# A change to a kernel

A Trainium2 kernel in raw Bass. Each change is traced through the code before it is run; then its result is given, and at the end why.

## The inputs

From the reference program:

~~~python
kernel_name = 'mk_adaln_d2_jaxref_r8_0b6299'
~~~

The reference program's inputs, by name, type and shape:

~~~text
L0_attn_x: float32 [2, 1024, 256]
L0_attn_Wq: float32 [256, 256]
L0_attn_bq: float32 [256]
L0_attn_Wk: float32 [256, 256]
L0_attn_bk: float32 [256]
L0_attn_Wv: float32 [256, 256]
L0_attn_bv: float32 [256]
L0_attn_Wo: float32 [256, 256]
L0_attn_bo: float32 [256]
L0_ffn_Wg: float32 [256, 8]
L0_ffn_w1: float32 [8, 256, 896]
L0_ffn_w3: float32 [8, 256, 896]
L0_ffn_w2: float32 [8, 896, 256]
L0_c: float32 [2, 256]
L0_wmod: float32 [256, 1536]
L1_attn_Wq: float32 [256, 256]
L1_attn_Wk: float32 [256, 256]
L1_attn_Wv: float32 [256, 256]
L1_attn_Wo: float32 [256, 256]
L1_attn_gamma: float32 [16]
L1_attn_beta: float32 [16]
L1_ffn_gate_w: float32 [4, 16, 256]
L1_ffn_expert_w: float32 [4, 16, 256, 256]
L1_c: float32 [2, 256]
L1_wmod: float32 [256, 1536]
~~~

## The kernel

This version passes the check below. Parts that the changes do not touch are left out, as marked.

~~~python
from contextlib import ExitStack
import concourse.bass as bass
from concourse import mybir
F32 = mybir.dt.float32
F32R = mybir.dt.float32r
BF16 = mybir.dt.bfloat16
U32 = mybir.dt.uint32
I32 = mybir.dt.int32
ALU = mybir.AluOpType
ACT = mybir.ActivationFunctionType
AX_X = mybir.AxisListType.X
P = 128
D = 256
KC = D // P
B = 2
S = 1024
TB = S // P
T = B * TB
HN = 16
HD = D // HN
NQ = 4
# ... lines 22 to 30 left out
SLOT_ROWS = E0 * REGION + 1024
# ... lines 32 to 36 left out
STK = 64
MH, ML = 48, 49
# ... lines 39 to 43 left out
class Tally:
    def __init__(self, sem):
        self.sem, self.n, self.at = sem, 0, {}
    def plan(self, label, k=1):
        self.n += k
        self.at[label] = self.n
    def wait(self, eng, label):
        eng.wait_ge(self.sem, self.at[label])
def adaln_kernel(nc, x, cT0, wmod0, wqkv0, bqkv0, wo0, bo0, wg, w1, w3, w2,
                 cT1, wmod1, wqkv1, wo1, gamma, beta, gw1, ew1, consts, out):
    ctx = ExitStack()
    with ctx:
        def sem(name):
            return ctx.enter_context(nc.semaphore(name))
        def tally(name):
            return Tally(sem(name))
# ... lines 60 to 62 left out
        slot_mem = nc.dram_tensor("slot_mem", [SLOT_ROWS, D], F32, kind="Internal").ap()
        qk_mem = nc.dram_tensor("qk_mem", [B, 2, 2, P, 2, S], F32, kind="Internal").ap()
# ... lines 65 to 78 left out
        BLK = sb("BLK", [P, 56], F32)
# ... lines 80 to 82 left out
        Q = sb("Q", [P, HN // 2, S], F32R, sa)
        K = [sb("KA", [P, HN // 2, S], F32R, sa), sb("KB", [P, HN // 2, S], F32R, sa)]
        V = sb("V", [P, TB, HN, HD + 1], F32, sa)
        PR = sb("PR", [P, 2, 4, S], F32, sa)
# ... lines 87 to 94 left out
        OT = sb("OT", [P, S], F32, sa)
        ON = sb("ON", [P, TB, D], F32, sa)
        GB = sb("GB", [P, 2, HD], F32, sa)
# ... lines 98 to 102 left out
        MR = sb("MR", [P, 2, 2 * TB * HN], F32, sa)
# ... lines 104 to 112 left out
        sb("BELOW", [P, 3 * (HN // 2) * S + TB * HN * (HD + 1) + 2 * 4 * S], F32, sh)
        HATS = sb("HATS", [P, 4, D], F32, sh)
        sh.close()
        BELOW_W = 3 * (HN // 2) * S + TB * HN * (HD + 1) + 2 * 4 * S + 2 * 2 * KC * P
        sh = ExitStack()
        sb("BELOW2", [P, 3 * (HN // 2) * S + TB * HN * (HD + 1)], F32, sh)
        STGR = sb("STGR", [P, 2, 2, S], F32R, sh)
        HTR = sb("HTR", [P, 2, KC, S], F32R, sh)
# ... lines 121 to 124 left out
        STG = {what: [STGR[:, a, n, :] for n in range(2)] for a, what in enumerate("qk")}
# ... lines 126 to 131 left out
        MR1 = sb("MR1", [P, 2, 2 * TB * HN], F32, sh)
        sh.close()
        MSQ, RK = [[m[:, n, :].rearrange("p (t w h) -> p t w h", t=TB, w=2) for m in (MR, MR1)] for n in range(2)]
        def v_kept(t):
            return VR[:, t // 4, t // 2 % 2, t % 2 * D:t % 2 * D + D].rearrange("p (h c) -> p h c", h=HN)
        zero_rows = OT[:, 0:2 * D]
        no_slots = MR[:, :, :].rearrange("p a b -> p (a b)")
        TABLE = ON[:, :, :].rearrange("p (a t) d -> p a (t d)", a=2)
        VALL = V[:, :, :, :].rearrange("p t h c -> p (t h c)")
        ANGLES = [VALL[:, n * S:n * S + S] for n in range(2)]
        TURN = MOD[:, 0, 0:P]
        BQ = BLK[:, 0:4]
# ... lines 144 to 148 left out
        HG = sb("HG", [P, 2, KC, P], F32, sf)
# ... lines 150 to 198 left out
        G0 = Q[:, 2:6, :].bitcast(F32).rearrange("p h (a c d) -> p (h a) c d", a=2, c=2)
# ... lines 200 to 208 left out
        XH = sb("XH", [P, KC, T * P], F32R, sg)
# ... lines 210 to 229 left out
        UNITS = [(L, b) for L in range(2) for b in range(B)]
        GROUPS = B * NQ
        LAST_ST = ("st", GROUPS - 1, TB - 1, 3)
        LAST_PV = ("pv", GROUPS - 1, TB - 1, 1)
        UNIT_PARTS = [(c, what, h) for c, what in ((0, "q"), (0, "k"), (1, "q"), (1, "k")) for h in range(2)]
# ... lines 235 to 258 left out
        stg_hi = tally("stg_hi")
        stg_lo = tally("stg_lo")
        sq_ready = tally("sq_ready")
# ... lines 262 to 271 stand in the diff
        tr_done = tally("tr_done")
        ht_hi = tally("ht_hi")
# ... lines 274 to 279 stand in the diff
        angle_tr = sem("angle_tr")
        table = sem("table")
        raw_ready = tally("raw_ready")
# ... lines 283 to 312 left out
        zero_t = sem("zero_t")
# ... lines 314 to 362 left out
        for n in range(4):
            mod_w.plan(n, 16)
            mod_mm.plan(n, B)
            mod_ready.plan((n, "rows"), 2 * B if n % 2 else 2)
            for b in range(B):
                mod_ready.plan((n, b))
        for L in range(2):
# ... lines 370 to 385 left out
        for L, b in UNITS:
# ... lines 387 to 393 left out
            for u in UNIT_PARTS:
                for what in (qk_mm, stg_hi, stg_lo) + ((sq_ready, sum_mm) if L else (raw_ready, rot_mm, turned, y_ready)):
                    what.plan((L, b) + u)
# ... lines 397 to 406 stand in the diff
                return [(0, w)]
            return [(0, 384), (384, 256)] if w == 640 else [(0, 512), (512, w - 512)]
        COVER = 13
        PV_AT = (((1, 2), (1, 3)), ((1, 3), (1, 3)))
        OTR_AT = (((7, 1), (4, 2)), ((6, 0), (3, 0)))
        TAIL_AT = ({"move": (-6, 1), "ont": (1, 2), "low": (1, 3), "prj": (2, 1), "gate": (2, 3), "add": (3, 1)},
                   {"move": (-6, 1), "ont": (0, 2), "low": (0, 3), "prj": (1, 1), "gate": (1, 3), "add": (2, 1)})
        def steps(L):
# ... lines 415 to 422 left out
            for g in range(GROUPS + 1):
                for n in range(TB * 4):
# ... lines 425 to 431 left out
                    for c, (late, at) in enumerate(PV_AT[L]):
# ... lines 433 to 435 left out
                    for half in range(2):
                        if (k, j) == OTR_AT[L][half] and 0 <= g - half < GROUPS:
                            seq.append(("otr", g - half, half))
                    for what, (late, at) in TAIL_AT[L].items():
                        t = (g - NQ) * TB + k - late
# ... lines 441 to 448 left out
        def tile_v(t):
            return PS[:, (4, 5, 0, 1)[t % 4], 0:D]
        def tile_transposed(use, t):
# ... lines 452 to 460 stand in the diff
            def __init__(self):
                self.pe = self.act = self.dve = self.pool = self.rows = 0.0
                self.free, self.done = {}, {}
# ... lines 464 to 494 left out
        for L in range(2):
# ... lines 496 to 498 left out
            for st in FIRST_MAXES if L == 0 else ():
# ... lines 500 to 506 left out
            for st in STEPS[L]:
# ... lines 508 to 510 left out
                if st[0] == "max":
                    for c, (c0, w) in enumerate(max_chunks(st[2])):
# ... lines 513 to 517 left out
                        plan.rows = plan.read_by_dve(banks, ready, 0.14 + 0.00107 * w)
                elif st[0] == "msc":
                    plan.done[st] = plan.read_by_dve((), plan.rows, 0.9)
# ... lines 521 to 530 left out
                elif st[0] == "st":
# ... lines 532 to 535 left out
                    _, g, k, j = st
                    banks = plan.choose(wide if k < 4 else narrow)
                    take(key, banks, reader, key)
                    w = S - k * P
# ... lines 540 to 546 left out
                elif st[0] == "pv":
                    pv_done.plan(key)
                    _, g, k, c = st
# ... lines 550 to 572 left out
                elif st[0] == "low":
                    ont.plan((L, 0, st[1]))
                    plan.done[st] = plan.read_by_dve((bank[(L, 0, "ont", st[1])],), plan.done[("ont", st[1])], 0.42)
                elif st[0] == "prj":
# ... lines 577 to 580 left out
                    plan.done[st] = plan.products(banks, 0.8, plan.done[("low", t)])
# ... lines 582 to 588 left out
            b = B - 1
# ... lines 590 to 608 left out
        def between(first):
            slots = [[] for _ in range(2 * T + 2)]
# ... lines 611 to 633 left out
        def scale_tile(eng, use, t, h, done):
            b = ((0 if use[0] == "F" else use[2] * TB) + t) // TB
            done(eng.tensor_tensor(h, h, MOD[:, b, D:2 * D], ALU.mult))
# ... lines 637 to 639 left out
        class Links:
            def __init__(self, eng, sem_):
                self.eng, self.sem, self.n = eng, sem_, 0
            def __call__(self, ins):
                self.n += 1
                ins.then_inc(self.sem, 1)
# ... lines 646 to 654 stand in the diff
            def load(eng, part):
# ... lines 656 to 668 stand in the diff
                return PS[:, bank[key], k * P - 512:512]
            return PS[:, bank[key]:bank[key] + 2, :].rearrange("p a c -> p (a c)")[:, k * P:S]
        block = ctx.enter_context(nc.Block())
        @block.sync
        def _(sp):
# ... lines 674 to 676 left out
            def attention_loads(L):
# ... lines 678 to 686 left out
                    sp.dma_start(BQ[:, :], bqkv0[0:1, 0:2 * D].rearrange("a (n p) -> p (a n)", p=P),
                                 allow_slow_non_contiguous=True).then_inc(w_load.sem, 16)
                else:
# ... lines 690 to 710 stand in the diff
                    continue
                g, key = st[1], (0, 0) + st
                scratch = max_rows[g, :, :]
# ... lines 714 to 716 left out
                for j in range(4):
                    row = STK * (j % 2) + MH
                    sp.dma_start(Q[row:row + 2, 2 * (g % NQ) + j // 2, :].bitcast(F32),
                                 scratch[16 * j:16 * j + 16, :].rearrange("(h i) q -> h (i q)", h=2)
                                 ).then_inc(m_rows.sem, 16)
                for c in range(max(1, ZEROINGS * g // GROUPS), ZEROINGS * (g + 1) // GROUPS):
                    sp.dma_start(zrows[c], no_slots).then_inc(zeroed, 16)
# ... lines 724 to 726 left out
            for n, w in enumerate((w1, w3, w2)):
                sp.dma_start(raw_weights(n).rearrange("p (k n) -> p k n", k=HC if n == 2 else KC),
                             w[0].rearrange("(k p) n -> p k n", p=P)).then_inc(wr_load[n], 16)
            for n, w in enumerate((w1, w3, w2)):
# ... lines 731 to 735 left out
            def slot_rows(s):
                sp.dma_start(XT[:, s % 2, :], slot_mem[bass.ds(slot_at(s), SLOT), :]).then_inc(xs_load[s % 2], 16)
# ... lines 738 to 741 left out
            for s in range(SLOTS):
# ... lines 743 to 745 left out
                row = slot_at(s)
                sp.wait_ge(y_evac, s + 1)
                sp.dma_start(slot_mem[bass.ds(row, SLOT), :], YO[:, s % 2, :]).then_inc(y_out[s % 2], 16)
# ... lines 749 to 778 left out
        def _(pool):
            link = Links(pool, pool_chain)
            def ffn_shifts(n, tile_of, tiles=range(T)):
                use = ("F", n)
                mod_ready.wait(pool, (2 * n + 1, "rows"))
# ... lines 784 to 786 left out
            def rotate_columns(b):
                def low(n):
                    c, what, h = UNIT_PARTS[n]
                    cols = slice(512 * h, 512 * h + 512)
                    stg_hi.wait(pool, (0, b, c, what, h))
                    raw = STG[what][1][:, cols]
                    pool.tensor_tensor(raw, raw.bitcast(F32), STG[what][0][:, cols].bitcast(F32),
                                       ALU.subtract).then_inc(stg_lo.sem, 1)
                for n, (c, what, h) in enumerate(UNIT_PARTS):
                    cols = slice(512 * h, 512 * h + 512)
# ... lines 797 to 807 stand in the diff
                        pv_done.wait(pool, (L, 0, "pv", NQ - 1, t, 1))
                        if t == 0:
                            v_ready.wait(pool, (L, 1, TB - 1))
                        ins = pool.tensor_copy(V[:, t, :, 0:HD], v_kept(t))
                        if L:
                            ins = pool.tensor_copy(V[:, t, :, HD:HD + 1], RK[1][:, t, 1, :, None])
# ... lines 814 to 819 left out
                    _, g, k, j = st
                    key = (L, b) + st
                    if loads.get(g):
# ... lines 823 to 826 left out
                        loads[g].pop(0)(pool)
# ... lines 828 to 830 left out
                                       pattern=[[1, P]], channel_multiplier=-1).then_inc(p_mask.sem, 1)
                b = B - 1
                for t in range(TB):
# ... lines 834 to 842 stand in the diff
            for b in range(B):
                rotate_columns(b)
            mask(0, 0)
# ... lines 846 to 850 left out
            def next_raw(p, n):
# ... lines 852 to 858 left out
                src = (w1, w3, w2)[n][bass.ds(expert_at[p + 1], 1), :, :].rearrange("a (k p) n -> p (a k) n", p=P)
                pool.dma_start(raw_weights(n).rearrange("p (k n) -> p k n", k=HC if n == 2 else KC), src).then_inc(wr_next[n], 16)
# ... lines 861 to 863 left out
            for t in range(T):
                pool.wait_ge(idx_ready, t // TB + 1)
                for c in range(2):
                    pool.indirect_dma_start(slot_mem[:, :], bass.IndirectOffsetOnAxis(ap=IX[:, c, t:t + 1], axis=0),
                                            HF[:, t, :], None).then_inc(scattered, 16)
            pool.wait_ge(idx_ready, 4)
            for p in range(1, E0):
# ... lines 871 to 874 left out
                for n in range(3):
                    if p >= 2:
# ... lines 877 to 883 left out
                        hi, _ = split_weights(n, p % 2)
# ... lines 885 to 889 left out
            for t in range(T):
                if t >= GDEEP:
                    pool.wait_ge(g_used, t - GDEEP + 1)
                for c in range(2):
                    pool.indirect_dma_start(G0[:, t % GDEEP, c, :], None, slot_mem[:, :],
# ... lines 895 to 897 left out
            for c in range(2):
                pool.memset(Q[:, 4 * c:4 * c + 4, :].bitcast(F32), 0.0).then_inc(q_zero, 1)
# ... lines 900 to 916 left out
        def _(act):
# ... lines 918 to 931 left out
            def hat(use, t, h):
                if t >= 2 and use == ("F", 1):
                    tr_done.wait(act, (use, t - 2))
                act.activation(h, X[:, t, :], ACT.Identity, bias=SM[:, 4, t:t + 1],
                               scale=SM[:, 2, t:t + 1]).then_inc(x_hat.sem, 1)
            def transposed_hi(use, t):
                tr_done.wait(act, (use, t))
                if use == ("F", 0):
                    if t >= 2:
                        act.wait_ge(lg_mm, t - 1)
                    dst = HG[:, t % 2, :, :]
                else:
                    dst = XH[:, :, t * P:(t + 1) * P]
                act.activation(dst, tile_transposed(use, t).rearrange("p (k c) -> p k c", k=KC),
                               ACT.Copy).then_inc(ht_hi.sem, 1)
            def normalised_columns(L, b):
# ... lines 948 to 952 left out
                for t in range(TB):
# ... lines 954 to 956 left out
                    act.activation(HAT[t % 4], X[:, x_tile, :], ACT.Identity, bias=SM[:, 4, x_tile:x_tile + 1],
                                   scale=SM[:, 2, x_tile:x_tile + 1]).then_inc(xn_ready.sem, 1)
                for h in range(2):
                    for k in range(KC):
                        cols = slice(512 * h, 512 * h + 512)
                        ht_raw.wait(act, (L, b, h, k))
                        act.activation(HTT[0][:, k, cols], HTW[:, k, cols], ACT.Copy).then_inc(htt_hi.sem, 1)
            def rotate_columns(b):
                normalised_columns(0, b)
                def high(n):
                    c, what, h = UNIT_PARTS[n]
                    cols = slice(512 * h, 512 * h + 512)
                    y_ready.wait(act, (0, b, c, what, h))
                    act.activation(STG[what][0][:, cols], STG[what][1][:, cols].bitcast(F32), ACT.Copy).then_inc(stg_hi.sem, 1)
                for n, (c, what, h) in enumerate(UNIT_PARTS):
# ... lines 972 to 985 stand in the diff
                    v_mm.wait(act, (0, b, t))
                    act.activation(v_kept(t) if b else V[:, t, :, 0:HD], tile_v(t).rearrange("p (h c) -> p h c", h=HN),
                                   ACT.Copy).then_inc(v_ready.sem, 1)
            def project_columns(L, b):
                normalised_columns(L, b)
                for n, (c, what, h) in enumerate(UNIT_PARTS):
# ... lines 992 to 998 stand in the diff
                    if n >= 4:
                        sum_mm.wait(act, (L, b) + UNIT_PARTS[n - 4])
                    act.activation(SQR[:, n % 4, :], src, ACT.Square, bias=BC[:, 0:1]).then_inc(sq_ready.sem, 1)
# ... lines 1002 to 1009 left out
            def attend(L, b):
                for st in STEPS[L]:
# ... lines 1012 to 1014 left out
                    if st[0] == "st" and not on_vector(L, st):
                        _, g, k, j = st
# ... lines 1017 to 1021 left out
                        src = scores_of(key, k)
                        act.activation(PR[:, k % 2, j, k * P:S], src, ACT.Exp if L == 0 else ACT.Square,
                                       scale=1.0 if L else 0.25).then_inc(p_act.sem, 1)
                    if st[0] == "pv" and st[2] == 4 * st[3] + 3:
                        _, g, k, c = st
                        pv_done.wait(act, key)
                        if g:
                            o_tr.wait(act, (L, b, "otr", g - 1, c))
# ... lines 1030 to 1035 stand in the diff
            for n in range(2):
                act.activation(TABLE[:, n, :], PS[:, (0, 6)[n]:(2, 8)[n], :].rearrange("p a c -> p (a c)"), ACT.Copy).then_inc(table, 1)
            for b in range(B):
                rotate_columns(b)
# ... lines 1040 to 1079 left out
            act.wait_ge(zero_t, 2)
            for t in range(T):
# ... lines 1082 to 1087 left out
                act.activation(K[t % 2][:, t // 2, :].rearrange("p (a c) -> p a c", a=2),
                               zero_rows[:, None, :].to_broadcast([P, 2, 2 * D]), ACT.Copy)
            for b in range(B):
# ... lines 1091 to 1124 left out
                    run_between(l, {"hi": lambda t: layer_input_hi(l, t), "evac": lambda c: gate_evac(l + 1, c),
                                    "exp": lambda c: gate_exp_(l + 1, c)})
        @block.vector
        def _(dve):
# ... lines 1129 to 1134 stand in the diff
            dve.memset(MP[:, :, :, :], -BIG).then_inc(cvt, 1)
            dve.wait_ge(loaded, 48)
            dve.tensor_copy(IDB[:, :], ident).then_inc(cvt, 1)
            dve.tensor_copy(MQB[:, :], CST[:, C_MQ:C_MQ + P]).then_inc(cvt, 1)
            dve.tensor_copy(BE[:, :], CST[:, C_BE:C_BE + P]).then_inc(cvt, 1)
            dve.wait_ge(silu_c, 1)
            def spread(L):
                dve.tensor_copy(CB[:, :, :, :].rearrange("p k b c -> p (k b) c"),
                                CS[:, L, :, :].rearrange("p k b -> p (k b)")[:, :, None].to_broadcast([P, KC * B, P])
# ... lines 1144 to 1146 left out
            def modulation_rows(n):
                mod_mm.wait(dve, n)
                if n % 2 == 0:
                    src = PS[:, 3, 256:264].rearrange("p (w k b) -> p w k b", w=2, k=KC)
                    dve.tensor_copy(MODT[:, 0, :, :], src[:, 0, :, :]).then_inc(mod_ready.sem, 1)
                    dve.tensor_scalar(MODT[:, 1, :, :], src[:, 1, :, :], 1.0, None, ALU.add).then_inc(mod_ready.sem, 1)
                for b in range(B if n % 2 else 0):
                    src = modulation_of(b)
                    dve.tensor_copy(MOD[:, b, 0:D], src[:, 0:D]).then_inc(mod_ready.sem, 1)
                    dve.tensor_scalar(MOD[:, b, D:2 * D], src[:, D:2 * D], 1.0, None, ALU.add).then_inc(mod_ready.sem, 1)
                mod_ready.wait(dve, (n, "rows"))
            def modulation_gate(n, batches=range(B)):
# ... lines 1159 to 1167 left out
            def fold_feature_map():
                w_load.wait(dve, 1)
                heads = {k: wraw[:, k, 0:2 * D].rearrange("p (h c) -> p h c", c=HD) for k in range(KC)}
                for k in range(KC):
                    link(dve.tensor_tensor(heads[k], heads[k], GB[:, 0, None, :].to_broadcast([P, 2 * HN, HD]), ALU.mult))
                    link(dve.tensor_reduce(FS[:, k, :], heads[k], AX_X, ALU.add))
                    dve.scalar_tensor_tensor(out=heads[k], in0=FS[:, k, :, None].to_broadcast([P, 2 * HN, HD]), scalar=-1.0 / HD,
                                             in1=heads[k], op0=ALU.mult, op1=ALU.add).then_inc(w_folded, 1)
                link(dve.memset(BLK[:, :], 0.0))
                dve.tensor_reduce(BLK[:, 24:32], ident.rearrange("p (h c) -> p h c", c=HD), AX_X, ALU.add)
                link(dve.tensor_reduce(BC[:, 1:2], GB[:, 1, :], AX_X, ALU.add))
                link(dve.tensor_scalar(BC[:, 1:2], BC[:, 1:2], -1.0 / HD, None, ALU.mult))
                link(dve.tensor_scalar(GB[:, 1, :], GB[:, 1, :], BC[:, 1:2], None, ALU.add))
                link(dve.tensor_reduce(FS[:, 2, 0:HD], ident.rearrange("p (h c) -> p c h", c=HD), AX_X, ALU.add))
                link(dve.tensor_tensor(FS[:, 3, 0:HD], FS[:, 2, 0:HD], GB[:, 1, :], ALU.mult))
                dve.tensor_reduce(BC[:, 0:1], FS[:, 3, 0:HD], AX_X, ALU.add).then_inc(w_folded, 1)
            def low_weights(L):
# ... lines 1185 to 1187 left out
                for dst, raw in ((BZ, braw), (BOZ, boraw)) if L == 0 else ():
                    dve.scalar_tensor_tensor(out=dst[0:2, :], in0=dst[0:2, :].bitcast(F32), scalar=CST[0:2, C_SC:C_SC + 1],
# ... lines 1190 to 1215 left out
            def normalised_columns(L, b):
                if b == 0:
                    mod_mm.wait(dve, 2 * L)
                for h in range(2):
                    cols = slice(512 * h, 512 * h + 512)
                    xn_tr.wait(dve, (L, b, 4 * h + 3))
                    for k in range(KC):
                        dve.tensor_scalar(HTW[:, k, cols], PS[:, (6, 4)[h] + k, :], MODT[:, 1, k, b:b + 1],
                                          MODT[:, 0, k, b:b + 1], ALU.mult, ALU.add).then_inc(ht_raw.sem, 1)
                    for k in range(KC):
                        htt_hi.wait(dve, (L, b, h, k))
                        dve.tensor_tensor(HTT[1][:, k, cols], HTW[:, k, cols], HTT[0][:, k, cols],
                                          ALU.subtract).then_inc(htt_lo.sem, 1)
            def project_columns(L, b):
                normalised_columns(L, b)
                for n, (c, what, h) in enumerate(UNIT_PARTS):
                    u = (L, b, c, what, h)
                    sq_ready.wait(dve, u)
                    cols = slice(512 * h, 512 * h + 512)
                    dve.scalar_tensor_tensor(out=STG[what][1][:, cols], in0=PS[:, n % 4, :], scalar=BC[:, 0:1],
                                             in1=STG[what][0][:, cols].bitcast(F32), op0=ALU.add, op1=ALU.subtract).then_inc(stg_lo.sem, 1)
                sum_mm.wait(dve, (L, b) + UNIT_PARTS[-1])
                dve.tensor_copy(SUMS, PS[0:32, 6:8, :].rearrange("p a c -> p (a c)")).then_inc(sums_out.sem, 1)
                sums_tr.wait(dve, (L, b))
                link(dve.tensor_scalar(MSQ[b], PS[:, 6, 0:2 * TB * HN].rearrange("p (t w h) -> p t w h", t=TB, w=2),
                                       1.0 / HD, LN_EPS, ALU.mult, ALU.add))
                link(dve.reciprocal(RK[b], MSQ[b]))
                if b == 0:
                    dve.tensor_copy(V[:, :, :, HD:HD + 1].rearrange("p t h a -> p t (h a)"), RK[b][:, :, 1, :])
                dve.tensor_scalar(MSQ[b], MSQ[b], Z_EPS * HD, None, ALU.mult).then_inc(rk_ready.sem, 1)
                for t in range(TB):
                    v_mm.wait(dve, (L, b, t))
                    dve.tensor_tensor(v_kept(t) if b else V[:, t, :, 0:HD],
                                      PS[:, (4, 5, 0, 1)[t % 4], 0:D].rearrange("p (h c) -> p h c", h=HN),
                                      RK[b][:, t, 1, :, None].to_broadcast([P, HN, HD]), ALU.mult).then_inc(v_ready.sem, 1)
            def maxima(L, b, st):
                _, g, i, j = st
                for c, (c0, w) in enumerate(max_chunks(i)):
# ... lines 1254 to 1257 left out
            def rotate_columns(b):
                normalised_columns(0, b)
                def rotate(n):
                    c, what, h = UNIT_PARTS[n]
                    u, cols = (0, b, c, what, h), slice(512 * h, 512 * h + 512)
                    swapped, raw = PS[:, 2 + n % 2, :], STG[what][1][:, cols].bitcast(F32)
                    rot_mm.wait(dve, u)
                    link(dve.tensor_tensor(swapped, swapped, TABLE[:, 1, cols], ALU.mult))
# ... lines 1266 to 1269 left out
                for n in range(len(UNIT_PARTS)):
# ... lines 1271 to 1274 left out
                rotate(len(UNIT_PARTS) - 1)
# ... lines 1276 to 1282 left out
            def output_gate(L, b, t, src):
# ... lines 1284 to 1286 left out
                dve.tensor_tensor(GT2[:, t % 2, :], src, MOD[:, b, 2 * D:3 * D], ALU.mult).then_inc(gated.sem, 1)
            def attend(L, b):
                last_max = (L, b) + FIRST_MAXES[-1] + (1,)
                for st in STEPS[L]:
# ... lines 1291 to 1309 left out
                    if st[0] == "low":
# ... lines 1311 to 1313 left out
                    if st[0] == "st" and on_vector(L, st):
                        _, g, k, j = st
# ... lines 1316 to 1320 left out
                        src = scores_of(key, k)
                        dst = PR[:, k % 2, j, k * P:S]
                        link(dve.tensor_copy(dst, src))
                        dve.tensor_tensor(dst, src, dst, ALU.mult).then_inc(p_dve.sem, 1)
                    if st[0] == "otr":
                        _, g, half = st
                        o_tr.wait(dve, key)
                        if g or half:
                            on_ready.wait(dve, (L, b, "otr") + ((g, 0) if half else (g - 1, 1)))
                        if g == NQ:
                            on_tr.wait(dve, (L, 0, 4 * half + 3))
                        src = PS[:, bank[key], :].rearrange("p (t j c) -> p t j c", t=4, j=4)
# ... lines 1333 to 1339 left out
                        cols = slice(64 * (g % NQ), 64 * (g % NQ) + 64)
# ... lines 1341 to 1353 left out
            for n, at in enumerate((C_COS, C_SIN)):
                dve.tensor_copy(ANGLES[n].rearrange("p (t h c) -> p t h c", t=TB, h=8),
                                CST[:, at:at + TB * HD].rearrange("p (t c) -> p t c", c=HD)[:, :, None, :]
                                .to_broadcast([P, TB, 8, HD])).then_inc(angles, 1)
# ... lines 1358 to 1389 left out
            def choose(b):
                dve.wait_ge(lg_mm, (b + 1) * TB)
                half = slice(b * TB, (b + 1) * TB)
# ... lines 1393 to 1401 left out
                dve.tensor_tensor(MM[:, half, :], RP[:, half, 0:E0], LG[:, half, 0:E0], ALU.not_equal).then_inc(route_in, 1)
# ... lines 1403 to 1408 left out
            def place(b):
                half = slice(b * TB, (b + 1) * TB)
# ... lines 1411 to 1420 left out
                dve.tensor_copy(IX[:, :, half], PF[:, :, half]).then_inc(idx_ready, 1)
# ... lines 1422 to 1484 left out
            def hidden_low(s, h):
                dve.wait_ge(hd_hi, s * 2 + h + 1)
                c0, w = HALF[h]
                chunks = slice(c0 // P, (c0 + w) // P)
# ... lines 1489 to 1508 left out
            dve.memset(zero_rows, 0.0).then_inc(zero_t, 1)
# ... lines 1510 to 1529 left out
            for b in range(B):
# ... lines 1531 to 1534 left out
            def gate_top(l, c):
                gt_tr.wait(dve, (l, c))
                tiles = slice(4 * c, 4 * c + 4)
# ... lines 1538 to 1542 left out
                dve.tensor_tensor(EX[:, tiles, :], LGT[:, tiles, :], M8[:, tiles, 0:1].to_broadcast([P, 4, E1]),
# ... lines 1544 to 1548 left out
            def gate_weights(l, c):
                gt_exp.wait(dve, (l, c))
                tiles = slice(4 * c, 4 * c + 4)
# ... lines 1552 to 1555 left out
                link(dve.tensor_tensor(weights, weights, SU[:, 1, tiles, None].to_broadcast([P, 4, E1]), ALU.mult))
# ... lines 1557 to 1610 left out
        def _(pe):
# ... lines 1612 to 1614 left out
            def exact(out_, pairs, first=True, last=True):
                for n, (a, w) in enumerate(pairs):
# ... lines 1617 to 1619 left out
            def modulation(n, batches=range(B)):
# ... lines 1621 to 1623 left out
                for b in batches:
                    for c, (c0, width) in enumerate(((0, 512), (512, 256))):
# ... lines 1626 to 1642 left out
            def free(key):
                for reader, label in bank_free[key]:
                    reader.wait(pe, label)
# ... lines 1646 to 1653 stand in the diff
                    last = c0 + w == (i + 1) * P
                    ins = pe.matmul(PS[:, to, 0:w], Q[:, pair, i * P:(i + 1) * P], keys[:, pair, c0:c0 + w],
                                    start=True, stop=not last, skip_group_check=True)
# ... lines 1657 to 1671 left out
            def columns_of(L, b, n, to):
                c, what, h = UNIT_PARTS[n]
                at = "qk".index(what) * D + c * P
                cols, tokens = slice(at, at + P), slice(512 * h, 512 * h + 512)
                for k in range(KC):
                    htt_lo.wait(pe, (L, b, h, k))
                exact(to, [(w[:, k, cols], x[:, k, tokens]) for k in range(KC)
                           for w, x in ((WH, HTT[0]), (WL, HTT[0]), (WH, HTT[1]))]).then_inc(qk_mm.sem, 1)
            def v_rows(L, b, t):
                tokens = slice(t * P, (t + 1) * P)
# ... lines 1682 to 1685 left out
            def rotate_columns(b):
                normalised_columns(0, b)
                def swap(n):
                    c, what, h = UNIT_PARTS[n]
                    raw_ready.wait(pe, (0, b, c, what, h))
                    if n >= 2 or b:
                        y_ready.wait(pe, (0, b) + UNIT_PARTS[n - 2] if n >= 2 else (0, b - 1) + UNIT_PARTS[n + 6])
                    pe.matmul(PS[:, 2 + n % 2, :], TURN, STG[what][1][:, 512 * h:512 * h + 512].bitcast(F32),
                              start=True, stop=True).then_inc(rot_mm.sem, 1)
                for n in range(len(UNIT_PARTS)):
                    if n >= 2:
                        raw_ready.wait(pe, (0, b) + UNIT_PARTS[n - 2])
# ... lines 1698 to 1704 left out
                swap(len(UNIT_PARTS) - 1)
# ... lines 1706 to 1711 left out
                if b == B - 1:
                    v_ready.wait(pe, (0, b, TB - 1))
            def project_columns(L, b):
                normalised_columns(L, b)
                def square_sums(n):
                    c, what, h = UNIT_PARTS[n]
                    sq_ready.wait(pe, (L, b) + UNIT_PARTS[n])
                    kind = 2 * "qk".index(what) + c
                    ins = pe.matmul(PS[0:32, 6 + h, :], BLK[:, 24 - 8 * kind:56 - 8 * kind], SQR[:, n % 4, :], start=n < 2, stop=n >= 6,
                                    skip_group_check=True)
                    ins.then_inc(sum_mm.sem, 1)
                for n in range(len(UNIT_PARTS)):
                    if n == 0 and b:
                        v_ready.wait(pe, (L, b - 1, TB - 1))
                    if n >= 4:
                        stg_lo.wait(pe, (L, b) + UNIT_PARTS[n - 4])
                        sq_ready.wait(pe, (L, b) + UNIT_PARTS[n - 4])
# ... lines 1729 to 1733 left out
                for n in (4, 5):
                    stg_lo.wait(pe, (L, b) + UNIT_PARTS[n])
# ... lines 1736 to 1744 left out
                if b == B - 1:
# ... lines 1746 to 1751 left out
            def output_product(L, b, t, dst):
                if L == 0:
                    exact(dst, [(BE[:, :], BOZ[:, :])], last=False)
                exact(dst, [(a[:, t % 2, k, :], w[:, k, :]) for k in range(KC)
                            for a, w in ((HTH, WOH), (HTH, WOL), (HTL, WOH))], first=L == 1).then_inc(pr_done.sem, 1)
# ... lines 1757 to 1764 stand in the diff
                        output_transposes_of(L, 0, t)
                    if st[0] == "prj":
                        t = st[1]
# ... lines 1768 to 1777 left out
                    elif st[0] == "st":
                        _, g, k, j = st
# ... lines 1780 to 1782 left out
                        pair, keys = 2 * (g % NQ) + j // 2, K[j % 2]
                        for c in range(2):
# ... lines 1785 to 1788 left out
                            ins = pe.matmul(PS[:, to, lo - 512 * c:512], keys[:, pair, k * P:(k + 1) * P], Q[:, pair, lo:hi],
                                            start=True, stop=True)
                        ins.then_inc(st_done.sem, 1)
                    elif st[0] == "pv":
                        _, g, k, c = st
                        p_mask.wait(pe, (L, b, "st", g, k, 3))
                        if g >= NQ:
# ... lines 1796 to 1799 left out
                        for j in range(4):
                            ins = pe.matmul(PS[32 * j:32 * j + HD + 1, 4 + c, lo - 512 * c:512], V[:, k, 4 * (g % NQ) + j, :],
# ... lines 1802 to 1804 left out
                    elif st[0] == "otr":
                        _, g, half = st
                        free(key)
                        o_evac.wait(pe, (L, b, "pv", g, 4 * half + 3, half))
                        for a in range(4):
                            t = 4 * half + a
# ... lines 1811 to 1813 left out
                b = B - 1
# ... lines 1815 to 1834 left out
            for b in range(B):
# ... lines 1836 to 1849 left out
            for b in range(B):
                pe.wait_ge(route_in, b + 1)
                half = slice(b * TB * E0, (b + 1) * TB * E0)
                pe.matmul(PS[:, 6 + b, 64:64 + TB * E0], CST[:, C_TRI:C_TRI + P], chosen[:, half], start=True, stop=True)
                pe.matmul(PS[:, 6 + b, 128:128 + TB * E0], CST[:, C_ONE:C_ONE + P], chosen[:, half],
# ... lines 1855 to 1868 left out
            def slot_up(s, moving, ready):
                pe.wait_ge(xs_lo, s + 1)
                pe.wait_ge(up_ready, ready)
                for h, (c0, w) in enumerate(HALF):
# ... lines 1873 to 1879 left out
            def hidden_transposes(s):
                if s:
                    pe.wait_ge(hd_lo, 2 * s)
                for h, (c0, w) in enumerate(HALF):
# ... lines 1884 to 1915 left out
            for b in range(B):
# ... lines 1917 to 1919 left out
            def gate_logits(l, c):
# ... lines 1921 to 1927 left out
                cols = slice(c * 512, (c + 1) * 512)
                exact(PS[:, 6, :], [(g[:, l, k, :], r[:, k, cols]) for k in range(KC)
# ... lines 1930 to 1938 left out
            def product(n, par, t):
                pe.wait_ge(ev_b, n * T + (t + T - 3))
                cols = slice(t * P, (t + 1) * P)
                exact(PS[:, 2 + t % 4, :], [(r[:, k, cols], w[:, par, k, :, :].rearrange("p e m -> p (e m)"))
# ... lines 1943 to 2029 left out
~~~

## The check

Each version is built for the chip and then run in the instruction-level simulator with its race detector on. The run must end, and the outputs must be finite and agree with the reference within bounds. A version can fail by a data race, a semaphore race, a deadlock, NaN or inf, wrong values, a read of memory that it has not written, or a refusal by the build. The simulator fills memory that was never written with NaN and refuses most reads of bytes that still belong to an earlier tile.

## Change 1, to the kernel above

~~~diff
--- before.py
+++ after.py
@@ -262,10 +262,10 @@
         sum_mm = tally("sum_mm")
         rk_ready = tally("rk_ready")
         v_mm = tally("v_mm")
-        stg_out = {what: tally(f"stg_out_{what}") for what in "qk"}
+        stg_out = {(what, h): tally(f"stg_out_{what}{h}") for what in "qk" for h in range(2)}
         sums_out = tally("sums_out")
         sums_tr = tally("sums_tr")
-        qk_rows = [[tally(f"qk_rows{b}_{n}") for n in range(2)] for b in range(B)]
+        qk_rows = [[tally(f"qk_rows{b}_{g}") for g in range(NQ)] for b in range(B)]
         x_hat = tally("x_hat")
         scaled = tally("scaled")
         h_ready = tally("h_ready")
@@ -274,6 +274,7 @@
         ht_lo = tally("ht_lo")
         v_ready = tally("v_ready")
         v_moved = tally("v_moved")
+        rows_side = sem("rows_side")
         rows_init = sem("rows_init")
         ones_init = sem("ones_init")
         angles = sem("angles")
@@ -397,10 +398,12 @@
             if L:
                 for what in (rk_ready, sums_out, sums_tr):
                     what.plan((L, b))
+            for g in range(NQ):
+                qk_rows[b][g].plan((L, b), 16 * (14 if (L, b) == (0, 1) else 12))
             for c in range(2):
-                qk_rows[b][c].plan((L, b), 16 * (14 if (L, b) == (0, 1) else 12))
                 for what in "qk":
-                    stg_out[what].plan((L, b, c), 16)
+                    for h in range(2):
+                        stg_out[what, h].plan((L, b, c), 16)
         def max_chunks(i):
             w = (i + 1) * P
             if w <= 512:
@@ -452,9 +455,9 @@
             return PS[:, t % transposes_in_flight(use), 0:D]
         FIRST_MAXES = [("max", 0, i, j) for i in range(TB) for j in range(4)]
         def maxes_beside_unit(n):
-            return FIRST_MAXES[4 * n - 8:4 * n - 4] if n >= 2 else []
+            return FIRST_MAXES[4 * n - 16:4 * n - 12] if n >= 4 else []
         def maxes_beside_v(t):
-            return FIRST_MAXES[24 + t:25 + t]
+            return FIRST_MAXES[16 + 2 * t:18 + 2 * t]
         bank, bank_free, last_reader = {}, {}, {}
         class Forecast:
             HOP, FREE = 0.17, 0.06
@@ -646,9 +649,10 @@
                 self.eng.wait_ge(self.sem, self.n)
         def staging_free(eng, L, b):
             for what in "qk":
-                stg_out[what].wait(eng, (L, B - 1, 1))
+                for h in range(2):
+                    stg_out[what, h].wait(eng, (L, B - 1, 1))
             v_mm.wait(eng, (L, B - 1, TB - 1))
-        def stacked_rows(L, b, c):
+        def stacked_rows(L, b, g):
             order = [(what, h, n) for what in "qk" for h in range(2) for n in range(3)]
             if (L, b) == (0, 1):
                 order = [("none", h, 0) for h in range(2)] + order
@@ -656,13 +660,14 @@
                 what, h, r = part
                 if what == "none":
                     row = STK * h + MH
-                    return eng.dma_start(Q[row:row + 2, 4 * c:4 * c + 4, :].bitcast(F32), slot_mem[0:8 * S // D, :].rearrange(
-                        "(p n a) d -> p n (a d)", p=2, n=4)).then_inc(qk_rows[b][c].sem, 16)
-                stg_out[what].wait(eng, (L, b, c))
-                src = qk_mem[b, c, "qk".index(what)].rearrange("(p h d) n s -> h n d p s", p=4, h=2)
-                dst = (Q if what == "q" else K[h])[STK * h + HD * r:STK * h + HD * r + HD, 4 * c:4 * c + 4, :].bitcast(F32)
+                    return eng.dma_start(Q[row:row + 2, 2 * g:2 * g + 2, :].bitcast(F32), slot_mem[0:4 * S // D, :].rearrange(
+                        "(p n a) d -> p n (a d)", p=2, n=2)).then_inc(qk_rows[b][g].sem, 16)
+                for half in range(2):
+                    stg_out[what, half].wait(eng, (L, b, g // 2))
+                src = qk_mem[b, g // 2, "qk".index(what)].rearrange("(g p h d) n s -> g h n d p s", g=2, p=2, h=2)
+                dst = (Q if what == "q" else K[h])[STK * h + HD * r:STK * h + HD * r + HD, 2 * g:2 * g + 2, :].bitcast(F32)
                 n = r // 2 if what == "q" else r % 2
-                return eng.dma_start(dst, src[h, n]).then_inc(qk_rows[b][c].sem, 16)
+                return eng.dma_start(dst, src[g % 2, h, n]).then_inc(qk_rows[b][g].sem, 16)
             return [(lambda eng, part=part: load(eng, part)) for part in order]
         def scores_of(key, k):
             if k >= 4:
@@ -690,21 +695,25 @@
                     sp.dma_start(GB[:, 0, :], gamma).then_inc(w_load.sem, 16)
                     sp.dma_start(GB[:, 1, :], beta).then_inc(w_load.sem, 16)
             attention_loads(0)
-            def staged_out(L, b, c, what):
-                stg_lo.wait(sp, (L, b, c, what, 1))
-                sp.dma_start(qk_mem[b, c, "qk".index(what)],
-                             STGR[:, "qk".index(what), :, :].bitcast(F32)).then_inc(stg_out[what].sem, 16)
+            def staged_out(L, b, c):
+                for what in "qk":
+                    for h in range(2):
+                        cols = slice(512 * h, 512 * h + 512)
+                        stg_lo.wait(sp, (L, b, c, what, h))
+                        sp.dma_start(qk_mem[b, c, "qk".index(what), :, :, cols],
+                                     STGR[:, "qk".index(what), :, cols].bitcast(F32)).then_inc(stg_out[what, h].sem, 16)
             def staged_batches(L):
-                for b in range(B):
-                    for c in range(2):
-                        staged_out(L, b, c, "q")
-                        staged_out(L, b, c, "k")
-                    for load in stacked_rows(L, 0, b):
+                staged_out(L, 0, 0)
+                staged_out(L, 0, 1)
+                for g in range(NQ):
+                    for load in stacked_rows(L, 0, g):
                         load(sp)
+                    if g < 2:
+                        staged_out(L, 1, g)
             sp.wait_ge(zero_t, 1)
             zrows = slot_mem.rearrange("(c p r) d -> c p (r d)", p=P, r=2)
             sp.dma_start(zrows[0], no_slots).then_inc(zero_first, 16)
-            sp.wait_ge(rows_init, 5)
+            sp.wait_ge(rows_init, 3)
             staged_batches(0)
             for st in STEPS[0]:
                 if st[0] != "ms":
@@ -797,11 +806,12 @@
                     raw = STG[what][1][:, cols].bitcast(F32)
                     rot_mm.wait(pool, (0, b, c, what, h))
                     pool.tensor_tensor(raw, raw, TABLE[:, 0, cols], ALU.mult).then_inc(turned.sem, 1)
-                    if n:
+                    if n % 4:
                         low(n - 1)
-                low(len(UNIT_PARTS) - 1)
+                    if n % 4 == 3:
+                        low(n)
             def mask(L, b):
-                loads = {2: stacked_rows(L, 1, 0), 4: stacked_rows(L, 1, 1)}
+                loads = {g + 1: stacked_rows(L, 1, g) for g in range(NQ)}
                 for st in STEPS[L]:
                     if st[0] == "move":
                         t = st[1]
@@ -834,9 +844,6 @@
                     gated.wait(pool, (L, b, t))
                     tile = X[:, b * TB + t, :]
                     pool.tensor_tensor(tile, tile, GT2[:, t % 2, :], ALU.add).then_inc(x_new.sem, 1)
-            for n, (rows, value) in enumerate(((K[0][0:STK], 1.0), (K[0][STK:P], 0.0), (Q, 0.0), (K[1][0:STK], 0.0), (K[1][STK:P], 1.0))):
-                pool.memset(rows[:, :, :].bitcast(F32), value).then_inc(rows_init, 1)
-                pool.wait_ge(rows_init, n + 1)
             pool.wait_ge(angle_tr, 2)
             pool.memset(V[:, :, :, HD:HD + 1], 1.0).then_inc(ones_init, 1)
             pool.wait_ge(table, 2)
@@ -972,14 +979,15 @@
                     u = (0, b, c, what, h)
                     qk_mm.wait(act, u)
                     if c or b:
-                        stg_out[what].wait(act, (0, b, 0) if c else (0, b - 1, 1))
+                        stg_out[what, h].wait(act, (0, b, 0) if c else (0, b - 1, 1))
                     kind = 2 * "qk".index(what) + c
                     act.activation(STG[what][1][:, 512 * h:512 * h + 512].bitcast(F32), PS[:, n % 2, :], ACT.Identity,
                                    bias=BQ[:, kind:kind + 1]).then_inc(raw_ready.sem, 1)
-                    if n >= 2:
+                    if n % 4 >= 2:
                         high(n - 2)
-                high(6)
-                high(7)
+                    if n % 4 == 3:
+                        high(n - 1)
+                        high(n)
                 if b == 0:
                     act.wait_ge(ones_init, 1)
                 for t in range(TB):
@@ -992,7 +1000,7 @@
                     u = (L, b, c, what, h)
                     qk_mm.wait(act, u)
                     if c or b:
-                        stg_out[what].wait(act, (L, b, 0) if c else (L, b - 1, 1))
+                        stg_out[what, h].wait(act, (L, b, 0) if c else (L, b - 1, 1))
                     src = PS[:, n % 4, :]
                     act.activation(STG[what][0][:, 512 * h:512 * h + 512], src, ACT.Identity,
                                    bias=BC[:, 0:1]).then_inc(stg_hi.sem, 1)
@@ -1030,6 +1038,11 @@
                         act.activation(OT[:, 512 * c:512 * c + 512], PS[:, 4 + c, :], ACT.Copy).then_inc(o_evac.sem, 1)
                 for t in range(TB):
                     output_high(L, B - 1, t)
+            act.wait_ge(rows_side, 4)
+            act.wait_ge(zero_t, 1)
+            for n, rows in enumerate((Q, K[0], K[1])):
+                act.activation(rows[:, :, :], no_slots[:, None, 0:1].to_broadcast([P, HN // 2, S]), ACT.Identity,
+                               bias=(BLK[:, 4 + n:5 + n] if n else 0.0)).then_inc(rows_init, 1)
             act.wait_ge(cvt, 5)
             high_weights(0)
             act.wait_ge(angle_tr, 2)
@@ -1129,6 +1142,9 @@
             link = Links(dve, chain)
             dve.sem_inc(ev_b, T)
             dve.memset(no_slots, 0.0).then_inc(zero_t, 1)
+            for h in range(2):
+                dve.memset(BLK[STK * h:STK * h + STK, 5 + h:6 + h], 1.0).then_inc(rows_side, 1)
+                dve.memset(BLK[STK * h:STK * h + STK, 6 - h:7 - h], 0.0).then_inc(rows_side, 1)
             dve.memset(PS[:, 4:6, :], 0.0).then_inc(psum_zero, 1)
             dve.memset(BZ[:, :].bitcast(F32), 0.0).then_inc(cvt, 1)
             dve.memset(BOZ[:, :].bitcast(F32), 0.0).then_inc(cvt, 1)
@@ -1646,8 +1662,8 @@
             def max_products(L, b, st):
                 _, g, i, j = st
                 pair, keys = 2 * (g % NQ) + j // 2, K[j % 2]
-                if (i, j) == (0, 0) and g % 2 == 0:
-                    qk_rows[g // NQ][g % NQ // 2].wait(pe, (L, g // NQ))
+                if (i, j) == (0, 0):
+                    qk_rows[g // NQ][g % NQ].wait(pe, (L, g // NQ))
                 for c, (c0, w) in enumerate(max_chunks(i)):
                     free((L, b) + st + (c,))
                     to = bank[(L, b) + st + (c,)]
@@ -1757,8 +1773,8 @@
             def attend(L, b):
                 for st in STEPS[L]:
                     key = (L, b) + st
-                    if L == 1 and st[0] == "st" and st[2:] == (0, 0) and st[1] % 2 == 0:
-                        qk_rows[st[1] // NQ][st[1] % NQ // 2].wait(pe, (L, st[1] // NQ))
+                    if L == 1 and st[0] == "st" and st[2:] == (0, 0):
+                        qk_rows[st[1] // NQ][st[1] % NQ].wait(pe, (L, st[1] // NQ))
                     if st[0] == "ont":
                         t = st[1]
                         on_ready.wait(pe, (L, b, "otr", NQ - 1, t // 4))
~~~

### Trace

1. The hunks in order:
- `stg_out` goes from 2 to 4 semaphores, `qk_rows` from 4 to 8, and `rows_side` is new.
- The plans follow: 12 or 14 loads per (b, g), and one `stg_out` increment of 16 per (L, b, c) for each (what, h).
- `maxes_beside_unit` and `maxes_beside_v` split the 32 first maxima differently.
- `staging_free` waits on four `stg_out` semaphores. `stacked_rows` takes a group and writes pairs 2g..2g+1.
- `staged_out` sends column halves, and `staged_batches` is reordered.
- `rows_init` falls from 5 to 3.
- Pool's `low` order changes, its loads move to groups 1..4, and its Q/K memsets go.
- ScalarE's `high` order changes, and it now fills Q, K[0] and K[1].
- VectorE writes BLK columns 5 and 6.
- TensorE waits for rows at every group.

2. Does the new fill give the old values? The old one set K[0] to 1 on partitions 0..63 and 0 on 64..127, K[1] to the opposite, and Q to 0. With h=0, `BLK[0:64, 5:6]` is 1 and `BLK[0:64, 6:7]` is 0. With h=1, `BLK[64:128, 6:7]` is 1 and `BLK[64:128, 5:6]` is 0. The bias is `BLK[:, 4+n:5+n]`: n=1 takes column 5 for K[0], n=2 takes column 6 for K[1], and Q gets 0.0. The input is element 0 of `no_slots`, zeroed by `dve.memset(no_slots, 0.0).then_inc(zero_t, 1)`. Identity of 0 plus bias gives the old values.

3. Are those reads ordered? ScalarE waits for `rows_side >= 4`, which is exactly the four memsets, and for `zero_t >= 1`, the first of that semaphore's increments. The second, after `memset(zero_rows)`, comes much later on VectorE's queue. The BQ DMA writes columns 0..3, apart from 5 and 6. The later `memset(BLK[:, :], 0.0)` sits in `fold_feature_map`, whose call is not printed. Its whole-tile write already had to follow ScalarE's BQ bias reads, and the new bias reads precede those on the same queue. Lines 144-148 are left out. Operands are legal: `[P,1,1]` broadcasts to `[P,8,1024]`, partitions start at 0 or 64, and the bias is a `[P,1]` fp32.

4. Who waited on the removed Pool memsets? The printed consumer is sync, now `rows_init >= 3`, matching three increments. Each comes on its activation's completion, so three cover all of Q and both K tiles. Pool's remaining start keeps `angle_tr`, `ones_init` and `table`. ScalarE's `rows_side` wait depends only on VectorE's first instructions, which wait for nothing in the printed lines, so no cycle opens with `silu_c` or `cvt`.

5. Shapes of a load, g=3. `qk_mem[b, 1, x]` is [128,2,1024], and 128 = g2·p2·h2·d16. `src[1, h, n]` is [16,2,1024]. The destination `2*g:2*g+2` is pairs 6..7 on 16 partitions, the same shape. The old pair was 4c+p4 with p4=2(g%2)+p, which equals 2g+p. For g=0 it is pairs 0..1. The `none` load takes 4·1024/256 = 16 rows, 4096 floats, against 2·2·1024 in Q. `zrows[0]` covers 256 rows, so the source stays inside zeroed DRAM. Its wait on `zero_first` lies in unprinted lines.

6. Can two DMAs share a `stg_out` semaphore in flight? For (q, 0) the values are 16 at (0,0,0), 32 at (0,0,1), 48 at (0,1,0), 64 at (0,1,1). The second DMA waits for `stg_lo` of c=1, whose staging ScalarE wrote only after `stg_out[what, h].wait(...)` for c=0. So 16 is complete before the next is issued. The Trainium skill's DMA page warns of exactly this mixing for overlapping DMAs, and the chain excludes it. `qk_rows[b][g]` collects 12 (or 14) loads and is waited only at its full count.

7. Does the half-column staging overwrite anything being sent? The c=1, h=0 write touches columns 0..511 only and waits for that half's DMA. The h=1 DMA reads 512..1023. Hi and lo both sit in the half, and `stg_lo` follows `stg_hi` for that unit, on Pool in layer 0 and through `sq_ready` in layer 1. Disjoint bytes.

8. Does the new order of `high` and `low` deadlock? ScalarE: n=2 runs high 0; n=3 runs high 1, 2, 3; n=4 needs `stg_out["q", 0]` = 16. Pool: n=1 turned 1, low 0; n=2 low 1; n=3 turned 3, low 2, low 3. High 3 needs `y_ready(3)`, hence `rot_mm(3)` and turned 3. Turned 3 precedes both lows. TensorE's swap needs raw 3, issued before high 3, and `y_ready(1)`. Its column product 4 needs raw 2, not raw 4. High 0 and low 0 need nothing of unit 4, so the q half leaves and n=4 proceeds. Units 6 and 7 repeat this: high 4, then 5, 6, 7; low 6 and 7 after turned 7. The old lag would have had low 3 behind turned 4; the modulo removes it.

9. Sync order in layer 0: both c of batch 0, rows g=0, staging (1,0), rows g=1, staging (1,1), rows g=2, 3. Maxima in batch 1 at n=4 wait for `qk_rows[0][0]`, which needs only batch 0 staging and `rows_init`. Staging (1,0) sits behind rows g=0, likewise batch 0 only. No cycle.

10. Maxima counts: units 4..7 take 0..15, V tiles take 16..31 two at a time. All 32, once, in order, all group 0. Bank choice and release (lines 500-506) are left out; TensorE still calls `free` for each chunk.

11. Pool's loads: group g+1 overwrites pairs 2g..2g+1 of Q and both K. For g=0, at group 1, the last readers are group 0 scores, and group 1 uses pairs 2..3. For g=3, at group 4, TensorE's scores are on pairs 0..1. Group 4's maxima wait for `qk_rows[1][0]`, loaded in group 1, so no circular need. The guard is in unprinted lines 823-826, which the diff leaves alone; its generality in g cannot be shown. `m_rows` writes of group g+4 follow its maxima, which wait for the full 14 at b=1, `none` included.

12. Layer 1 staging starts after TensorE has passed every layer 0 row wait and score, so rewriting `qk_mem`, Q and K is ordered. TensorE waits at each group's (0,0) score, matching the finer semaphores. Seven more semaphores are modest against the 256 on the core, of which some are reserved, though the total cannot be formed.

13. Nothing printed fails. The riskiest new access is Pool's load over the pairs of the group just finished, its guard being out of sight; next is ScalarE's restaging, closed by `stg_out[what, h].wait`. The forecast is a pass.

Verdict before the run: it passes the check (chance of passing: 80 in 100).

### Result

The version passed the check. It also gave the right result on a Trainium2 chip.

## Why change 1 passed

A near version failed with a semaphore race:

~~~text
SemaphoreRace: Activation (I-3806) waits for semaphore $130 stg_out_q >= 16, which can be met by SP (I-66) (incremented it to 16) and also by SP (I-68) (incremented it to 32): on hardware the wait may pass after either.
~~~

From that version to this one (the hunks that bear on the fault; 3 others are left out):

~~~diff
--- before.py
+++ after.py
@@ -263,5 +263,5 @@
         rk_ready = tally("rk_ready")
         v_mm = tally("v_mm")
-        stg_out = {what: tally(f"stg_out_{what}") for what in "qk"}
+        stg_out = {(what, h): tally(f"stg_out_{what}{h}") for what in "qk" for h in range(2)}
         sums_out = tally("sums_out")
         sums_tr = tally("sums_tr")
@@ -404,5 +404,5 @@
                 for what in "qk":
                     for h in range(2):
-                        stg_out[what].plan((L, b, c, h), 16)
+                        stg_out[what, h].plan((L, b, c), 16)
         def max_chunks(i):
             w = (i + 1) * P
@@ -700,5 +702,5 @@
                         stg_lo.wait(sp, (L, b, c, what, h))
                         sp.dma_start(qk_mem[b, c, "qk".index(what), :, :, cols],
-                                     STGR[:, "qk".index(what), :, cols].bitcast(F32)).then_inc(stg_out[what].sem, 16)
+                                     STGR[:, "qk".index(what), :, cols].bitcast(F32)).then_inc(stg_out[what, h].sem, 16)
             def staged_batches(L):
                 staged_out(L, 0, 0)
@@ -978,5 +980,5 @@
                     qk_mm.wait(act, u)
                     if c or b:
-                        stg_out[what].wait(act, (0, b, 0, h) if c else (0, b - 1, 1, h))
+                        stg_out[what, h].wait(act, (0, b, 0) if c else (0, b - 1, 1))
                     kind = 2 * "qk".index(what) + c
                     act.activation(STG[what][1][:, 512 * h:512 * h + 512].bitcast(F32), PS[:, n % 2, :], ACT.Identity,
~~~

The riskiest place is ScalarE's early reuse of half a staging buffer. It writes unit (c=1, "q", h=0) while the other column half may still be on its way to `qk_mem`.

In the near version both halves incremented `stg_out[what].sem`. The second DMA waits only for `stg_lo.wait(sp, (L, b, c, what, h))` with h=1, never for the first DMA. So two DMAs on one semaphore can be in flight, and the message says exactly that: `stg_out_q >= 16` can be met by SP (I-66) or SP (I-68). The pair is likely the h=0 and h=1 "q" transfers of batch 0, c=0.

Here each (what, h) has its own semaphore, and `stg_out[what, h].wait(act, (0, b, 0) if c else (0, b - 1, 1))` precedes each reuse within layer 0, with the same wait on (L, b) in layer 1. The next DMA on that semaphore waits for `stg_lo` of the new contents, which follow that wait. Within a layer its increment cannot mix with the previous one.

The deciding rule starts from the message: a wait on DMA increments must not be reachable by an increment that it does not count, and such an increment is safe when it is ordered after the wait or after the increments that the wait counts. The Trainium skill's page on DMA bandwidth and descriptors gives the hardware side: up to 16 engines finish independently, so two in-flight DMAs on one semaphore can fill a count before the first has landed.

The trace in hindsight. The forecast was right. Step 6 decided it, asking whether two DMAs can share a `stg_out` semaphore in flight; step 7 adds that the halves are disjoint bytes. Recounted: 16, 32, 48, 64 in layer 0; seven more semaphores (2 + 4 + 1); maxima 0..15 beside units and 16..31 beside V. Step 6 covers layer 0 only. The turn to layer 1 has no wait under `if c or b` and relies on `staging_free`, whose calls are not printed. Step 3 rests on the unseen call of `fold_feature_map`, step 5 on the unseen `zero_first` wait, step 10 on unseen bank choice, step 11 on the unseen guard before Pool's loads, and step 12 asserts an order without quoting a line. The pass settles these for the simulator; the correct chip result is separate evidence.

To carry over. When one DMA is split into two that may be in flight together, check for each wait on their semaphores that every increment it does not count is ordered after that wait or after the increments that it counts.
